# A change to a kernel

A Trainium2 kernel in raw Bass. Each change is traced through the code before it is run; then its result is given, and at the end why.

## The inputs

From the reference program:

~~~python
kernel_name = 'mk_vit_tower_postln_d1_tok_img768_r4_ac5911'
~~~

The reference program's inputs, by name, type and shape:

~~~text
x: float32 [32, 64, 64, 3]
L0_tok_W: float32 [768, 192]
L0_tok_b: float32 [192]
L0_tok_pos_emb: float32 [16, 192]
L0_attn_Wq: float32 [192, 192]
L0_attn_bq: float32 [192]
L0_attn_Wk: float32 [192, 192]
L0_attn_bk: float32 [192]
L0_attn_Wv: float32 [192, 192]
L0_attn_bv: float32 [192]
L0_attn_Wout: float32 [192, 192]
L0_attn_bout: float32 [192]
L0_ffn_W1: float32 [8, 192, 768]
L0_ffn_b1: float32 [8, 768]
L0_ffn_W2: float32 [8, 768, 192]
L0_ffn_b2: float32 [8, 192]
L0_ffn_Wr: float32 [192, 8]
L0_ffn_br: float32 [8]
~~~

## The kernel

This version passes the check below. Parts that the changes do not touch are left out, as marked.

~~~python
from contextlib import ExitStack
import concourse.bass as bass
from concourse import mybir
F32 = mybir.dt.float32
F32R = mybir.dt.float32r
U32 = mybir.dt.uint32
ALU = mybir.AluOpType
ACT = mybir.ActivationFunctionType
AX = mybir.AxisListType.X
P = 128
PATCH = 16
CHANNELS = 3
HEADS = 12
TOP_K = 2
LN_EPS = 1e-5
BANK = 512
WARM_START = 10
WARM_SCORES = (4, 4, 4, 4)
WARM_ATTEND = 0
WARM_EXTRACT = 7
WARM_NORM = 6
WARM_COPY = 5
def build(nc, x, tok_w, tok_b, pos, wq, bq, wk, bk, wv, bv, wout, bout, w1, b1, w2, b2, wr, br, out):
    IMGS, SIDE = x.shape[0], x.shape[1]
    E = tok_w.shape[1]
    NP = SIDE // PATCH
    PATCHES = NP * NP
    TOKENS = IMGS * PATCHES
    PATCH_DIM = PATCH * PATCH * CHANNELS
    RUN = PATCH * CHANNELS
    KC = PATCH_DIM // P
    HD = E // HEADS
    EH = E // 2
    PAIR = 2 * HD
    RT = P // PAIR
    EA, EB = P, E - P
    EXPERTS, HID = w1.shape[0], w1.shape[2]
    HT = HID // P
    HALF = TOKENS // 2
    SCALE = float(HD) ** -0.5
    AS = NP * 2 * IMGS
    SC = [2 * AS, 2 * AS, AS, AS]
    assert NP * IMGS == P and KC * P == PATCH_DIM and 2 * EB == P and PAIR == IMGS and RT == NP
    assert HEADS * HD == E and EB == 2 * PAIR
    assert EXPERTS == 8 and TOKENS == BANK and NP == 4 and HT == 6
    W1A, W1B = slice(0, HID), slice(HID, 2 * HID)
    with ExitStack() as ctx:
        def sb(name, shape, dt=F32):
            return ctx.enter_context(nc.sbuf_tensor(name, shape, dt))
        def sem(name):
            return ctx.enter_context(nc.semaphore(name))
        low = ctx.enter_context(nc.psum_tensor("banks_0_3", [P, 4, BANK], F32))
        high = ctx.enter_context(nc.psum_tensor("banks_4_7", [P, 4, BANK], F32))
        bank = [(low if i < 4 else high)[:, i % 4, :] for i in range(8)]
# ... lines 55 to 59 left out
        wT = [sb(f"{n}T", [EH, 2, E]) for n in ("wq", "wk", "wv")]
        wqk_tail = sb("wqk_tail", [EH, 2, 2, EB])
        woutT_a = sb("woutT_a", [EA, E])
        woutT_b = sb("woutT_b", [P, E])
        BROWS = EXPERTS * HT + 3
        QA, KA, QKB = range(EXPERTS * HT, BROWS)
# ... lines 66 to 81 left out
        hT = sb("hT", [EH, 2, TOKENS])
# ... lines 83 to 108 left out
        first = sb("first", [P, NP, EXPERTS])
# ... lines 110 to 119 left out
        part = sb("part", [P, NP, E])
        y2 = sb("y2", [P, NP, E])
        y_out = sb("y_out", [P, NP, E])
        def stage(scope):
            return lambda name, shape: scope.enter_context(nc.sbuf_tensor(name, shape, F32))
# ... lines 125 to 130 left out
        with ExitStack() as attention:
            of = stage(attention)
            q_a = of("q_a", [P, TOKENS])
            q_b = of("q_b", [EB, TOKENS])
            k_exp_a = of("k_exp_a", [P, PATCHES, 2, IMGS])
            k_exp_b = of("k_exp_b", [EB, PATCHES, 2, IMGS])
            shifted = [of(f"shifted{i}", [P, c]) for i, c in enumerate(SC)]
            expd = [of(f"expd{i}", [P, c]) for i, c in enumerate(SC)]
            prob = [of(f"prob{i}", [P, c]) for i, c in enumerate(SC)]
# ... lines 140 to 143 left out
        RAW = 3
        h_raw = [sb(f"h_raw{i}", [P, TOKENS]) for i in range(RAW)]
        h_hi = [sb(f"h_hi{i}", [P, HT, TOKENS], F32R) for i in range(2)]
        h_lo = [sb(f"h_lo{i}", [P, HT, TOKENS], F32R) for i in range(2)]
        x_in = [sem(f"x_in{i}") for i in range(2)]
        bias_in = sem("bias_in")
        w_in = [sem(f"w_in{i}") for i in range(4)]
        tokw_in = [sem(f"tokw_in{i}") for i in range(2)]
# ... lines 152 to 160 left out
        tp_full = sem("tp_full")
        tp_act = sem("tp_act")
        tp_dve = sem("tp_dve")
        pack_ready = sem("pack_ready")
        h_done = sem("h_done")
        h_dve = sem("h_dve")
        hb_ready = sem("hb_ready")
        qk_done = sem("qk_done")
        v_done = sem("v_done")
        q_ready = sem("q_ready")
        k_ready = sem("k_ready")
        v_raw_ready = sem("v_raw_ready")
        v_ready = sem("v_ready")
        score_done = sem("score_done")
# ... lines 175 to 180 left out
        probT_ready = sem("probT_ready")
        attn_done = sem("attn_done")
# ... lines 183 to 196 left out
        xlo_ready = sem("xlo_ready")
# ... lines 198 to 214 left out
        y2_ready = sem("y2_ready")
        out_ready = sem("out_ready")
        x_src = x.rearrange("b (hp i) w c -> hp b (i w c)", hp=NP)
        x_half = xin.shape[1] // 2
        x_runs = xin[:, :].rearrange("p (s i wp r) -> p s wp i r", s=2, i=PATCH // 2, wp=NP)
        x_pack_runs = x_pack[:, :, :].rearrange("p wp (s i r) -> p s wp i r", s=2, i=PATCH // 2)
        tokw_src = tok_w.rearrange("(c p) e -> p c e", p=P)
        out_dst = out.rearrange("b (hp wp) e -> wp hp b e", hp=NP)
        w2_src = w2.rearrange("e (t p) d -> e p t d", p=P)
        T_X = [0, 1, 2, 5, 6, 7]
        T_WQ, T_WK, T_BIAS, T_H, T_WV, T_WOUT = 3, 4, 8, 9, 11, 12
        def wait_item_slot(pe, n):
            if n >= 4:
                pe.wait_ge(tp_dve if n % 2 else tp_act, (n - 4) // 2 + 1)
        def tile_bank(t, par):
            return (t + 2 * par) % 4
        ORDER = [("up", 0), ("up", 1), ("down", 0), ("up", 2), ("down", 1), ("up", 3), ("up", 4),
                 ("down", 2), ("up", 5), ("down", 3)]
        LAST_ORDER = [("up", 0), ("up", 1), ("down", 0), ("up", 2), ("down", 1), ("up", 3), ("up", 4),
                      ("up", 5), ("down", 2), ("down", 3)]
        def by_patch(a):
            return a.rearrange("p (wp hp q) -> p hp wp q", wp=NP, hp=NP)
        block = ctx.enter_context(nc.Block())
        @block.sync
        def _(sp):
            for half in range(2):
                cols = slice(x_half * half, x_half * (half + 1))
                sp.dma_start(xin[:, cols], x_src[:, :, cols]) \
                    .then_inc(x_in[half], 16)
                chunks = slice(KC // 2 * half, KC // 2 * (half + 1))
                sp.dma_start(tokw_sb[:, chunks, :], tokw_src[:, chunks, :]).then_inc(tokw_in[half], 16)
            sp.dma_start(bias_rows[0:EXPERTS * HT, :],
                         b1.rearrange("e (t p) -> (e t) p", p=P)).then_inc(bias_in, 16)
            for row, src in ((QA, bq), (KA, bk)):
                src = src.unsqueeze(0)
                sp.dma_start(bias_rows[row:row + 1, :], src[:, 0:EA]).then_inc(bias_in, 16)
                half = slice(EB * (row - QA), EB * (row - QA + 1))
                sp.dma_start(bias_rows[QKB:QKB + 1, half], src[:, EA:E]).then_inc(bias_in, 16)
            for n, w in ((2, wv), (3, wout)):
                sp.dma_start(w_nat[n][:, :, :], w.rearrange("(c p) e -> p c e", p=EH)) \
                    .then_inc(w_in[n], 16)
            def load_w1(e, slot):
                sp.dma_start(raw1[slot][:, W1A], w1[e, 0:EA, :]).then_inc(raw1_in[slot], 16)
                for half in range(2):
                    sp.dma_start(raw1[slot][EB * half:EB * (half + 1), W1B], w1[e, EA:E, :]) \
                        .then_inc(raw1_in[slot], 16)
            def load_w2(e, slot):
                sp.dma_start(raw2[slot][:, :, :], w2_src[e]).then_inc(raw2_in[slot], 16)
            for e in range(2):
                load_w1(e, e)
                load_w2(e, e)
            with sp.Fori(0, (EXPERTS - 2) // 2) as i:
                for j in range(2):
                    e = i * 2 + j
                    sp.wait_ge(w1_lo_ready, i * 4 + 2 * (j + 1))
                    load_w1(e + 2, j)
                    sp.wait_ge(w2_lo_ready, i * 2 + (j + 1))
                    load_w2(e + 2, j)
            for wp in range(NP):
                sp.wait_ge(out_ready, wp + 1)
                sp.dma_start(out_dst[wp], y_out[:, wp, :]) \
                    .then_inc(out_done, 16)
            sp.wait_ge(out_done, 16 * NP)
        @block.gpsimd
        def _(pool):
            steps = [0]
            def chain(ins):
                steps[0] += 1
                ins.then_inc(pool_step, 1)
                pool.wait_ge(pool_step, steps[0])
# ... lines 285 to 314 left out
            def split_w1(slot, e):
                pool.wait_ge(w1_hi_ready, e + 1)
                nc.gpsimd.tensor_tensor(w1_lo[slot][:, :], raw1[slot][:, W1A],
                                        w1_hi[slot][:, W1A].bitcast(F32), ALU.subtract) \
                    .then_inc(w1_lo_ready, 1)
                pool.wait_ge(w1_lo_ready, e * 2 + 1)
                tail = w1_hi[slot][EB:P, W1B]
                nc.gpsimd.tensor_tensor(tail, raw1[slot][EB:P, W1B], tail.bitcast(F32),
                                        ALU.subtract).then_inc(w1_lo_ready, 1)
                pool.wait_ge(w1_lo_ready, e * 2 + 2)
            def split_w2(slot, e):
                pool.wait_ge(w2_hi_ready, e + 1)
                nc.gpsimd.tensor_tensor(w2_s[slot][:, :, 1, :], raw2[slot][:, :, :],
                                        w2_s[slot][:, :, 0, :].bitcast(F32), ALU.subtract) \
                    .then_inc(w2_lo_ready, 1)
            pool.wait_ge(pos_in, 16 * (NP + 1))
            nc.gpsimd.tensor_tensor(pos_bias[:, :, :], pos_bc[:, :, :],
                                    tokb_bc[:, :].unsqueeze(1).broadcast_to([P, NP, E]),
                                    ALU.add).then_inc(pos_ready, 1)
            pool.wait_ge(small_in, 16 * 6)
            pool.wait_ge(h_dve, NP)
            nc.gpsimd.tensor_tensor(h_bout[:, :, :], h_tok[:, :, :],
                                    bout_bc[:, :].unsqueeze(1).broadcast_to([P, NP, E]),
                                    ALU.add).then_inc(hb_ready, 1)
            split_w1(0, 0)
            pool.wait_ge(v_raw_ready, NP)
            nc.gpsimd.tensor_tensor(v_tok[:, :, :], v_raw[:, :, :],
                                    bv_bc[:, :].unsqueeze(1).broadcast_to([P, NP, E]),
                                    ALU.add).then_inc(v_ready, 1)
            for r in range(RT):
                pool.wait_ge(sinv, r + 1)
                nc.gpsimd.tensor_tensor(
                    prob[r][:, :].rearrange("p (a k) -> p a k", k=IMGS),
# ... lines 348 to 358 left out
        def _(act):
            for n, w in enumerate((wq, wk)):
                act.dma_start(w_nat[n][:, :, :], w.rearrange("(c p) e -> p c e", p=EH)) \
                    .then_inc(w_in[n], 16)
            def take_item(n, dst, src):
                act.wait_ge(tp_full, n + 1)
                nc.scalar.copy(dst, src).then_inc(tp_act, 1)
            def pack(half):
                act.wait_ge(x_in[half], 16)
                nc.scalar.copy(x_pack_runs[:, half, 3], x_runs[:, half, 3]).then_inc(pack_ready, 1)
            pack(0)
            take_item(0, xT[:, 0, :], bank[0])
            take_item(2, xT[:, 2, :], bank[2])
            pack(1)
            act.wait_ge(tp_full, T_WK + 1)
            nc.scalar.copy(wqk_tail[:, :, 1, :], bank[0][0:EH, 0:2 * E]
                           .rearrange("p (c e) -> p c e", c=2)[:, :, EA:E])
# ... lines 376 to 378 left out
            take_item(T_H + 1, hT[:, 1, :], bank[(T_H + 1) % 4][0:EH, :])
            act.wait_ge(tp_full, T_WOUT + 1)
            nc.scalar.copy(woutT_b[:, :], bank[T_WOUT % 4][:, E:2 * E])
            take_item(T_WOUT, woutT_a[:, :], bank[T_WOUT % 4][:, 0:E])
            act.wait_ge(qk_done, 2)
            nc.scalar.activation(q_a[:, :], bank[0], ACT.Identity,
                                 bias=bias_cols[:, QA:QA + 1]).then_inc(q_ready, 1)
            act.wait_ge(qk_done, 3)
            nc.scalar.activation(q_b[:, :], bank[2][0:EB, :], ACT.Identity,
                                 bias=bias_cols[0:EB, QKB:QKB + 1]).then_inc(q_ready, 1)
            for wp in range(NP):
                act.wait_ge(v_done, wp + 1)
                nc.scalar.copy(v_raw[:, wp, :], bank[4 + wp][:, 0:E]).then_inc(v_raw_ready, 1)
            for r in range(RT):
                act.wait_ge(ssub, r + 1)
                nc.scalar.activation(expd[r][:, :], shifted[r][:, :], ACT.Exp,
                                     scale=SCALE).then_inc(sexp, 1)
            act.wait_ge(attn_done, 1)
            tail = low[0:EB, :, 0:AS].rearrange("p hp (wp h q) -> p hp wp h q", h=2, q=IMGS)
            for h in range(2):
# ... lines 399 to 412 left out
            def gelu(tile, n, b1_col, par, h_free):
                act.wait_ge(s1_done, n + 1)
                bias = bias_cols[:, bass.ds(b1_col, 1)]
                src = bank[tile_bank(tile, par)][:, :]
                if h_free is not None:
                    h_free()
                nc.scalar.activation(h_raw[tile % RAW][:, :], src, ACT.Gelu, bias=bias) \
                    .then_inc(gelu_done, 1)
                nc.scalar.activation(h_hi[par][:, tile, :], src, ACT.Gelu, bias=bias) \
                    .then_inc(gelu_done, 1)
            for t in range(HT):
                def free(t=t):
                    if t >= RAW:
                        act.wait_ge(h_lo_ready, t - RAW + 1)
# ... lines 427 to 429 left out
            def up_step(e, par_next):
                for t in range(HT):
                    n = e * HT + (HT + t)
                    def free(t=t, n=n):
                        act.wait_ge(h_lo_ready, n - (RAW - 1))
                        if t == 0:
                            act.wait_ge(acc_ready, e * NP + NP)
                    gelu(t, n, n, par_next, free)
# ... lines 438 to 446 left out
        def _(dve):
            def take_item(n, dst, src):
                dve.wait_ge(tp_full, n + 1)
                nc.vector.tensor_copy(dst, src).then_inc(tp_dve, 1)
            nc.vector.memset(acc[:, :, :, :], 0.0).then_inc(acc_ready, NP)
            dve.wait_ge(ident_ready, 1)
            def hi_w1(slot, landed):
                dve.wait_ge(raw1_in[slot], landed)
                nc.vector.tensor_copy(w1_hi[slot][:, :], raw1[slot][:, :]).then_inc(w1_hi_ready, 1)
            def hi_w2(slot, landed):
                dve.wait_ge(raw2_in[slot], landed)
                nc.vector.tensor_copy(w2_s[slot][:, :, 0, :], raw2[slot][:, :, :]) \
                    .then_inc(w2_hi_ready, 1)
            def pack(half):
                dve.wait_ge(x_in[half], 16)
                for wp in range(3):
                    nc.vector.tensor_copy(x_pack_runs[:, half, wp], x_runs[:, half, wp]) \
                        .then_inc(pack_ready, 1)
            pack(0)
            take_item(1, xT[:, 1, :], bank[1])
            dve.wait_ge(tp_full, T_WQ + 1)
            nc.vector.tensor_copy(wqk_tail[:, :, 0, :], bank[3][0:EH, 0:2 * E]
                                  .rearrange("p (c e) -> p c e", c=2)[:, :, EA:E])
            take_item(T_WQ, wT[0][:, :, :].rearrange("p c e -> p (c e)"), bank[3][0:EH, 0:2 * E])
            pack(1)
            take_item(5, xT[:, 3, :], bank[1])
            take_item(7, xT[:, 5, :], bank[3])
            dve.wait_ge(pos_ready, 1)
# ... lines 475 to 482 left out
            dve.wait_ge(masks_ready, 1)
            dve.wait_ge(tp_act, T_BIAS // 2 + 1)
            def expand_k(dst, src, rows, col):
                for h in range(2):
                    ins = nc.vector.tensor_scalar(dst[:, :, h, :],
                                                  src.rearrange("p (a k) -> p a k", k=IMGS),
                                                  bias_cols[rows, col:col + 1],
                                                  is_head[rows, h:h + 1], ALU.add, ALU.mult)
                ins.then_inc(k_ready, 1)
            dve.wait_ge(qk_done, 1)
            expand_k(k_exp_a, bank[1], slice(0, P), KA)
            dve.wait_ge(qk_done, 3)
            dve.wait_ge(q_ready, 2)
            expand_k(k_exp_b, bank[2][EB:P, :], slice(EB, P), QKB)
            def shift(r):
                scores = bank[r][:, 0:SC[r]].rearrange("p (a k) -> p a k", k=IMGS)
                dve.wait_ge(score_done, r + 1)
                nc.vector.tensor_reduce(row_max[r][:, :], scores, AX, ALU.max).then_inc(smax, 1)
                dve.wait_ge(smax, r + 1)
                nc.vector.tensor_tensor(
                    shifted[r][:, :].rearrange("p (a k) -> p a k", k=IMGS), scores,
                    row_max[r][:, :].unsqueeze(2).broadcast_to([P, SC[r] // IMGS, IMGS]),
                    ALU.subtract).then_inc(ssub, 1)
            def invert(r):
                dve.wait_ge(sexp, r + 1)
                nc.vector.tensor_reduce(row_sum[r][:, :],
                                        expd[r][:, :].rearrange("p (a k) -> p a k", k=IMGS),
                                        AX, ALU.add).then_inc(ssum, 1)
                dve.wait_ge(ssum, r + 1)
                nc.vector.reciprocal(row_inv[r][:, :], row_sum[r][:, :]).then_inc(sinv, 1)
            def turn(r):
                dve.wait_ge(prob_ready, r + 1)
                nc.vector.transpose(probT[r][:, :], prob[r][:, :]).then_inc(probT_ready, 1)
            shift(0)
            shift(1)
            invert(0)
            shift(2)
            invert(1)
            turn(0)
            shift(3)
            invert(2)
            turn(1)
            invert(3)
            turn(2)
            turn(3)
            both = high[:, :, 0:AS].rearrange("p hp (wp h q) -> p hp wp h q", h=2, q=IMGS)
            dve.wait_ge(attn_done, 2)
            def first_head(wp):
                nc.vector.tensor_scalar(by_patch(attn_first[:, :])[:, :, wp, :],
                                        both[:, :, wp, 0, :], is_head[:, 0:1], None,
                                        ALU.mult).then_inc(attn_step, 1)
            def second_head(wp):
                dve.wait_ge(attn_step, wp + 1)
                nc.vector.scalar_tensor_tensor(
                    out=by_patch(attnT_a[:, :])[:, :, wp, :], in0=both[:, :, wp, 1, :],
                    scalar=is_head[:, 1:2], in1=by_patch(attn_first[:, :])[:, :, wp, :],
                    op0=ALU.mult, op1=ALU.add).then_inc(attnT_ready, 1)
# ... lines 540 to 546 left out
            def add1(wp):
                dve.wait_ge(proj_done, wp + 1)
                nc.vector.tensor_tensor(y1[:, wp, :], bank[wp][:, 0:E], h_bout[:, wp, :],
                                        ALU.add).then_inc(y1_ready, 1)
            def moments(y, y_sem, wp, norm):
                dve.wait_ge(y_sem, wp + 1)
                nc.vector.bn_stats(stats[:, wp, :], y[:, wp, :]).then_inc(stats_ready, 1)
                dve.wait_ge(stats_ready, NP * norm + wp + 1)
                nc.vector.bn_aggr(mv[:, wp, :], stats[:, wp, :]).then_inc(mv_ready, 1)
            def scale(dst, y, wp, norm):
                dve.wait_ge(ln_std, NP * norm + wp + 1)
                nc.vector.reciprocal(rstd[:, wp:wp + 1], std[:, wp:wp + 1]).then_inc(rstd_ready, 1)
                dve.wait_ge(rstd_ready, NP * norm + wp + 1)
                return nc.vector.tensor_scalar(dst[:, wp, :], y[:, wp, :], mv[:, wp, 0:1],
                                               rstd[:, wp:wp + 1], ALU.subtract, ALU.mult)
# ... lines 562 to 584 left out
            def rt_step(ins, wait=True):
                rt_count[0] += 1
                ins.then_inc(rt, 1)
                if wait:
                    dve.wait_ge(rt, rt_count[0])
            def by_tile(a):
                return a.unsqueeze(2).broadcast_to([P, NP, EXPERTS])
            def h_split(t, par, gelus):
                dve.wait_ge(gelu_done, gelus)
                nc.vector.tensor_tensor(h_lo[par][:, t, :], h_raw[t % RAW][:, :],
                                        h_hi[par][:, t, :].bitcast(F32), ALU.subtract) \
                    .then_inc(h_lo_ready, 1)
# ... lines 597 to 635 left out
            def add_b2(e, wp):
                add_b2_after(e, wp, e * NP + (wp + 1))
            def add_b2_after(e, wp, count):
                dve.wait_ge(rest_ready, count)
                nc.vector.scalar_tensor_tensor(
                    out=rest[:, wp, :], in0=b2_bc[:, bass.ds(e, 1), :].rearrange("p a e -> p (a e)"),
                    scalar=gate[:, wp, bass.ds(e, 1)], in1=rest[:, wp, :],
                    op0=ALU.mult, op1=ALU.add).then_inc(rest_ready, 1)
            def combine(e, wp):
                dve.wait_ge(s2_done, e * NP + (wp + 1))
                dve.wait_ge(acc_ready, e * NP + (wp + 1))
                nc.vector.scalar_tensor_tensor(
                    out=acc[:, wp, :, :].rearrange("p a e -> p (a e)"), in0=bank[4 + wp][:, 0:2 * E],
                    scalar=gate[:, wp, bass.ds(e, 1)],
                    in1=acc[:, wp, :, :].rearrange("p a e -> p (a e)"),
                    op0=ALU.mult, op1=ALU.add).then_inc(acc_ready, 1)
            def fold(wp):
                done = (EXPERTS - 1) * NP + 2 * wp
                add_b2_after(EXPERTS - 1, wp, done + 1)
                dve.wait_ge(rest_ready, done + 2)
                for half in range(2):
                    dve.wait_ge(acc_ready, (EXPERTS - 1) * NP + wp + 1)
                    if half:
                        dve.wait_ge(folded, 2 * wp + 1)
                    nc.vector.tensor_tensor(rest[:, wp, :], rest[:, wp, :], acc[:, wp, half, :],
                                            ALU.add).then_inc(folded, 1)
            def step(e, par, landed1, landed2, last=False):
                if landed1 is not None:
                    hi_w1(par, landed1)
                hi_w2(1 - par, landed2)
                for kind, k in LAST_ORDER if last else ORDER:
                    if kind == "up":
                        h_split(k, 1 - par, (e * HT + (HT + k + 1)) * 2)
                    else:
                        combine(e, k)
                        if last:
                            add_b2_after(e, k, e * NP + NP + 2 * k)
                            fold(k)
                        else:
                            add_b2(e, k)
# ... lines 676 to 680 left out
            def invert_std(wp):
                dve.wait_ge(ln_std, NP + wp + 1)
                nc.vector.reciprocal(rstd[:, wp:wp + 1], std[:, wp:wp + 1]).then_inc(rstd_ready, 1)
            def finish(wp):
                dve.wait_ge(rstd_ready, NP + wp + 1)
                nc.vector.tensor_scalar(y_out[:, wp, :], y2[:, wp, :], mv[:, wp, 0:1],
                                        rstd[:, wp:wp + 1], ALU.subtract, ALU.mult) \
                    .then_inc(out_ready, 1)
# ... lines 689 to 706 left out
        def _(pe):
            def item(n, outs_ins):
                wait_item_slot(pe, n)
                for o, i_ in outs_ins:
                    k = i_.shape[0]
                    mm = pe.transpose(o, i_, ident[0:k, 0:k])
                mm.then_inc(tp_full, 1)
            pe.wait_ge(ident_ready, 1)
            def warm(n, b=bank[7], row=0):
                for _ in range(n):
                    pe.matmul(b[row:P, BANK - P:BANK], ident[:, row:P], ident[:, :],
                              start=True, stop=True)
            warm(WARM_START)
            def turn_w(n, w):
                pe.wait_ge(w_in[w], 16)
                item(n, [(bank[n % 4][0:EH, E * ci + EH * co:E * ci + EH * (co + 1)],
                          w_nat[w][:, co, EH * ci:EH * (ci + 1)]) for ci in range(2) for co in range(2)])
            def turn_x(c):
                item(T_X[c], [(bank[T_X[c] % 4][:, P * wp:P * (wp + 1)],
                               x_pack[:, wp, P * c:P * (c + 1)]) for wp in range(NP)])
            def embed(c):
                n = T_X[c]
                pe.wait_ge(tp_dve if n % 2 else tp_act, n // 2 + 1)
                for wp in range(NP):
                    mm = pe.matmul(bank[4 + wp][:, 0:E], xT[:, c, P * wp:P * (wp + 1)],
                                   tokw_sb[:, c, :], start=(c == 0), stop=(c == KC - 1))
                    if c == KC - 1:
                        mm.then_inc(h_done, 1)
            pe.wait_ge(pack_ready, NP)
            turn_x(0)
            turn_x(1)
            turn_x(2)
            pe.wait_ge(tokw_in[0], 16)
            embed(0)
            embed(1)
            turn_w(T_WQ, 0)
            embed(2)
            turn_w(T_WK, 1)
            pe.wait_ge(pack_ready, 2 * NP)
            turn_x(3)
            turn_x(4)
            turn_x(5)
            pe.wait_ge(tokw_in[1], 16)
            embed(3)
# ... lines 751 to 769 left out
            pe.wait_ge(tp_dve, T_H // 2 + 1)
            pe.wait_ge(tp_act, (T_H + 1) // 2 + 1)
            for w in (1, 0):
                if w == 0:
                    pe.wait_ge(tp_act, T_WOUT // 2 + 1)
                for ci in range(2):
                    mm = pe.matmul(bank[w], wT[w][:, ci, 0:EA], hT[:, ci, :],
                                   start=(ci == 0), stop=(ci == 1))
                mm.then_inc(qk_done, 1)
            for ci in range(2):
                mm = pe.matmul(bank[2], wqk_tail[:, ci, :, :].rearrange("p a e -> p (a e)"),
                               hT[:, ci, :], start=(ci == 0), stop=(ci == 1))
            mm.then_inc(qk_done, 1)
            pe.wait_ge(tp_dve, T_WV // 2 + 1)
            for wp in range(NP):
                for ci in range(2):
                    mm = pe.matmul(bank[4 + wp][:, 0:E], hT[:, ci, P * wp:P * (wp + 1)],
                                   wT[2][:, ci, :], start=(ci == 0), stop=(ci == 1))
                mm.then_inc(v_done, 1)
            pe.wait_ge(q_ready, 2)
            pe.wait_ge(k_ready, 2)
            for r in range(RT):
                rows = slice(PAIR * r, PAIR * (r + 1))
                for wp in range(NP):
                    for hp in range(NP):
                        a = wp * NP + hp
                        mm = pe.matmul(bank[r][IMGS * hp:IMGS * (hp + 1),
                                               2 * IMGS * wp:2 * IMGS * (wp + 1)],
                                  q_a[rows, IMGS * a:IMGS * (a + 1)],
                                  k_exp_a[rows, a, :, :].rearrange("p h k -> p (h k)"),
                                  start=True, stop=True)
                for wp in range(NP if r < 2 else 0):
                    for hp in range(NP):
                        a = wp * NP + hp
                        at = AS + 2 * IMGS * wp
                        mm = pe.matmul(bank[r][IMGS * hp:IMGS * (hp + 1), at:at + 2 * IMGS],
                                       q_b[rows, IMGS * a:IMGS * (a + 1)],
                                       k_exp_b[rows, a, :, :].rearrange("p h k -> p (h k)"),
                                       start=True, stop=True)
                mm.then_inc(score_done, 1)
                if r == 0:
                    pe.wait_ge(v_raw_ready, 1)
                warm(WARM_SCORES[r], bank[4])
            pe.wait_ge(v_ready, 1)
            def attend(r):
                pe.wait_ge(probT_ready, r + 1)
                for wp in range(NP):
                    cols = slice(2 * IMGS * wp, 2 * IMGS * (wp + 1))
                    for hp in range(NP):
                        rows = slice(IMGS * hp, IMGS * (hp + 1))
                        mm = pe.matmul(bank[4 + hp][PAIR * r:PAIR * (r + 1), cols],
                                       v_tok[rows, wp, PAIR * r:PAIR * (r + 1)],
                                       probT[r][rows, cols], start=True, stop=True)
                return mm
            def attend_tail(r):
                for wp in range(NP):
                    cols = slice(2 * IMGS * wp, 2 * IMGS * (wp + 1))
                    at = AS + 2 * IMGS * wp
                    for hp in range(NP):
                        rows = slice(IMGS * hp, IMGS * (hp + 1))
                        mm = pe.matmul(bank[hp][PAIR * r:PAIR * (r + 1), cols],
                                       v_tok[rows, wp, EA + PAIR * r:EA + PAIR * (r + 1)],
                                       probT[r][rows, at:at + 2 * IMGS], start=True, stop=True)
                return mm
            attend(0)
            warm(WARM_ATTEND, bank[4])
            attend(1)
            pe.wait_ge(ssub, RT)
            attend_tail(0)
            warm(WARM_ATTEND, bank[4])
            attend_tail(1).then_inc(attn_done, 1)
            attend(2)
            warm(WARM_ATTEND, bank[4])
            attend(3).then_inc(attn_done, 1)
            warm(WARM_EXTRACT, bank[0], EB)
            for wp in range(NP):
# ... lines 846 to 861 left out
            def router_logits():
                pe.wait_ge(x_copied, 2)
                for wp in range(NP):
                    tok = slice(P * wp, P * (wp + 1))
                    dst = bank[6][:, EXPERTS * wp:EXPERTS * (wp + 1)]
                    pe.matmul(dst, xa[:, tok], wr_a[:, :], start=True, stop=False)
                    mm = pe.matmul(dst, xb[0:EB, tok], wr_b[:, :], start=False, stop=True)
                mm.then_inc(logit_done, 1)
            def up(t, par, first=False):
                b = bank[tile_bank(t, par)][:, :]
                cols = slice(P * t, P * (t + 1))
                tail = slice(HID + P * t, HID + P * (t + 1))
                pe.matmul(b, w1_hi[par][:, cols], xa_hi[:, :], start=True, stop=False)
                pe.matmul(b, w1_lo[par][:, cols], xa_hi[:, :], start=False, stop=False)
                pe.matmul(b, w1_hi[par][:, tail], xb_hi[:, :], start=False, stop=False)
                if first:
                    pe.wait_ge(xlo_ready, 2)
                pe.matmul(b, w1_hi[par][:, cols], xa_lo[:, :], start=False, stop=False)
                pe.matmul(b, w1_hi[par][:, tail], xb_lo[:, :], start=False, stop=True) \
                    .then_inc(s1_done, 1)
            def down(wp, par):
                tok = slice(P * wp, P * (wp + 1))
                def hi(t, start=False, stop=False):
                    return pe.matmul(bank[4 + wp][:, 0:2 * E], h_hi[par][:, t, tok],
                                     w2_s[par][:, t, :, :].rearrange("p a e -> p (a e)"),
                                     start=start, stop=stop, skip_group_check=True)
                hi(0, start=True)
                for t in range(HT):
                    pe.matmul(bank[4 + wp][:, 0:E], h_lo[par][:, t, tok], w2_s[par][:, t, 0, :],
                              start=False, stop=False, skip_group_check=True)
                    if t > 0:
                        mm = hi(t, stop=(t == HT - 1))
                mm.then_inc(s2_done, 1)
            pe.wait_ge(xa_hi_ready, 1)
            pe.wait_ge(xb_hi_ready, 1)
            pe.wait_ge(w1_lo_ready, 2)
            for t in range(HT):
                if t >= 4:
                    pe.wait_ge(gelu_done, 2 * (t - 4 + 1))
                up(t, 0, first=(t == 0))
                if t == 3:
                    router_logits()
            def step(e, par, order=ORDER):
                for kind, k in order:
                    if kind == "up":
                        if k == 0:
                            pe.wait_ge(w1_lo_ready, e * 2 + 4)
                        pe.wait_ge(gelu_done, (e * HT + (HT + k - 3)) * 2)
                        up(k, 1 - par)
                    else:
                        if k == 0:
                            pe.wait_ge(w2_lo_ready, e + 1)
                            pe.wait_ge(h_lo_ready, e * HT + HT)
                        pe.wait_ge(acc_ready, e * NP + (k + 1))
                        down(k, par)
# ... lines 917 to 925 left out
_INS = ["x", "L0_tok_W", "L0_tok_b", "L0_tok_pos_emb", "L0_attn_Wq", "L0_attn_bq", "L0_attn_Wk",
        "L0_attn_bk", "L0_attn_Wv", "L0_attn_bv", "L0_attn_Wout", "L0_attn_bout", "L0_ffn_W1",
        "L0_ffn_b1", "L0_ffn_W2", "L0_ffn_b2", "L0_ffn_Wr", "L0_ffn_br"]
def kernel(**inputs):
# ... lines 930 to 934 left out
    for name in _INS:
        a = np.ascontiguousarray(inputs[name])
        arrays[f"in_{name}_dram"] = a
        args.append(nc.dram_tensor(f"in_{name}_dram", a.shape, mybir.dt.from_np(a.dtype),
                                   kind="ExternalInput").ap())
    images, side = inputs["x"].shape[0], inputs["x"].shape[1]
    shape = (images, (side // PATCH) ** 2, inputs["L0_tok_W"].shape[1])
    out = nc.dram_tensor("out_0_dram", shape, F32, kind="ExternalOutput").ap()
# ... lines 943 to 946 left out
~~~

## The check

Each version is built for the chip and then run in the instruction-level simulator with its race detector on. The run must end, and the outputs must be finite and agree with the reference within bounds. A version can fail by a data race, a semaphore race, a deadlock, NaN or inf, wrong values, a read of memory that it has not written, or a refusal by the build. The simulator fills memory that was never written with NaN and refuses most reads of bytes that still belong to an earlier tile.

## Change 1, to the kernel above

~~~diff
--- before.py
+++ after.py
@@ -15,8 +15,7 @@
 LN_EPS = 1e-5
 BANK = 512
 WARM_START = 10
-WARM_SCORES = (4, 4, 4, 4)
-WARM_ATTEND = 0
+WARM_SCORES = (4, 4)
 WARM_EXTRACT = 7
 WARM_NORM = 6
 WARM_COPY = 5
@@ -39,11 +38,12 @@
     HALF = TOKENS // 2
     SCALE = float(HD) ** -0.5
     AS = NP * 2 * IMGS
-    SC = [2 * AS, 2 * AS, AS, AS]
+    SC = [AS, AS, 2 * AS, 2 * AS]
     assert NP * IMGS == P and KC * P == PATCH_DIM and 2 * EB == P and PAIR == IMGS and RT == NP
     assert HEADS * HD == E and EB == 2 * PAIR
     assert EXPERTS == 8 and TOKENS == BANK and NP == 4 and HT == 6
     W1A, W1B = slice(0, HID), slice(HID, 2 * HID)
+    QUARTERS = 4
     with ExitStack() as ctx:
         def sb(name, shape, dt=F32):
             return ctx.enter_context(nc.sbuf_tensor(name, shape, dt))
@@ -131,9 +131,9 @@
         with ExitStack() as attention:
             of = stage(attention)
             q_a = of("q_a", [P, TOKENS])
-            q_b = of("q_b", [EB, TOKENS])
+            q_b = of("q_b", [P, TOKENS])
             k_exp_a = of("k_exp_a", [P, PATCHES, 2, IMGS])
-            k_exp_b = of("k_exp_b", [EB, PATCHES, 2, IMGS])
+            k_exp_b = of("k_exp_b", [P, PATCHES, 2, IMGS])
             shifted = [of(f"shifted{i}", [P, c]) for i, c in enumerate(SC)]
             expd = [of(f"expd{i}", [P, c]) for i, c in enumerate(SC)]
             prob = [of(f"prob{i}", [P, c]) for i, c in enumerate(SC)]
@@ -145,7 +145,7 @@
         h_raw = [sb(f"h_raw{i}", [P, TOKENS]) for i in range(RAW)]
         h_hi = [sb(f"h_hi{i}", [P, HT, TOKENS], F32R) for i in range(2)]
         h_lo = [sb(f"h_lo{i}", [P, HT, TOKENS], F32R) for i in range(2)]
-        x_in = [sem(f"x_in{i}") for i in range(2)]
+        x_in = [sem(f"x_in{i}") for i in range(QUARTERS)]
         bias_in = sem("bias_in")
         w_in = [sem(f"w_in{i}") for i in range(4)]
         tokw_in = [sem(f"tokw_in{i}") for i in range(2)]
@@ -161,7 +161,7 @@
         tp_full = sem("tp_full")
         tp_act = sem("tp_act")
         tp_dve = sem("tp_dve")
-        pack_ready = sem("pack_ready")
+        pack_ready = [sem(f"pack_ready{i}") for i in range(QUARTERS)]
         h_done = sem("h_done")
         h_dve = sem("h_dve")
         hb_ready = sem("hb_ready")
@@ -215,14 +215,16 @@
         y2_ready = sem("y2_ready")
         out_ready = sem("out_ready")
         x_src = x.rearrange("b (hp i) w c -> hp b (i w c)", hp=NP)
-        x_half = xin.shape[1] // 2
-        x_runs = xin[:, :].rearrange("p (s i wp r) -> p s wp i r", s=2, i=PATCH // 2, wp=NP)
-        x_pack_runs = x_pack[:, :, :].rearrange("p wp (s i r) -> p s wp i r", s=2, i=PATCH // 2)
+        x_part = xin.shape[1] // QUARTERS
+        x_runs = xin[:, :].rearrange("p (s i wp r) -> p s wp i r", s=QUARTERS, i=PATCH // QUARTERS,
+                                      wp=NP)
+        x_pack_runs = x_pack[:, :, :].rearrange("p wp (s i r) -> p s wp i r", s=QUARTERS,
+                                                  i=PATCH // QUARTERS)
         tokw_src = tok_w.rearrange("(c p) e -> p c e", p=P)
         out_dst = out.rearrange("b (hp wp) e -> wp hp b e", hp=NP)
         w2_src = w2.rearrange("e (t p) d -> e p t d", p=P)
-        T_X = [0, 1, 2, 5, 6, 7]
-        T_WQ, T_WK, T_BIAS, T_H, T_WV, T_WOUT = 3, 4, 8, 9, 11, 12
+        T_X = [0, 3, 2, 5, 6, 7]
+        T_WQ, T_WK, T_BIAS, T_H, T_WV, T_WOUT = 1, 4, 8, 9, 11, 12
         def wait_item_slot(pe, n):
             if n >= 4:
                 pe.wait_ge(tp_dve if n % 2 else tp_act, (n - 4) // 2 + 1)
@@ -237,12 +239,18 @@
         block = ctx.enter_context(nc.Block())
         @block.sync
         def _(sp):
-            for half in range(2):
-                cols = slice(x_half * half, x_half * (half + 1))
-                sp.dma_start(xin[:, cols], x_src[:, :, cols]) \
-                    .then_inc(x_in[half], 16)
+            def load_x(part):
+                cols = slice(x_part * part, x_part * (part + 1))
+                sp.dma_start(xin[:, cols], x_src[:, :, cols]).then_inc(x_in[part], 16)
+            def load_tokw(half):
                 chunks = slice(KC // 2 * half, KC // 2 * (half + 1))
                 sp.dma_start(tokw_sb[:, chunks, :], tokw_src[:, chunks, :]).then_inc(tokw_in[half], 16)
+            load_x(0)
+            load_tokw(0)
+            load_x(1)
+            load_x(2)
+            load_tokw(1)
+            load_x(3)
             sp.dma_start(bias_rows[0:EXPERTS * HT, :],
                          b1.rearrange("e (t p) -> (e t) p", p=P)).then_inc(bias_in, 16)
             for row, src in ((QA, bq), (KA, bk)):
@@ -337,7 +345,7 @@
                                     bout_bc[:, :].unsqueeze(1).broadcast_to([P, NP, E]),
                                     ALU.add).then_inc(hb_ready, 1)
             split_w1(0, 0)
-            pool.wait_ge(v_raw_ready, NP)
+            pool.wait_ge(v_raw_ready, 2)
             nc.gpsimd.tensor_tensor(v_tok[:, :, :], v_raw[:, :, :],
                                     bv_bc[:, :].unsqueeze(1).broadcast_to([P, NP, E]),
                                     ALU.add).then_inc(v_ready, 1)
@@ -363,13 +371,15 @@
             def take_item(n, dst, src):
                 act.wait_ge(tp_full, n + 1)
                 nc.scalar.copy(dst, src).then_inc(tp_act, 1)
-            def pack(half):
-                act.wait_ge(x_in[half], 16)
-                nc.scalar.copy(x_pack_runs[:, half, 3], x_runs[:, half, 3]).then_inc(pack_ready, 1)
+            def pack(part):
+                act.wait_ge(x_in[part], 16)
+                nc.scalar.copy(x_pack_runs[:, part, 3], x_runs[:, part, 3]).then_inc(pack_ready[part], 1)
             pack(0)
             take_item(0, xT[:, 0, :], bank[0])
+            pack(1)
+            pack(2)
             take_item(2, xT[:, 2, :], bank[2])
-            pack(1)
+            pack(3)
             act.wait_ge(tp_full, T_WK + 1)
             nc.scalar.copy(wqk_tail[:, :, 1, :], bank[0][0:EH, 0:2 * E]
                            .rearrange("p (c e) -> p c e", c=2)[:, :, EA:E])
@@ -384,11 +394,12 @@
             nc.scalar.activation(q_a[:, :], bank[0], ACT.Identity,
                                  bias=bias_cols[:, QA:QA + 1]).then_inc(q_ready, 1)
             act.wait_ge(qk_done, 3)
-            nc.scalar.activation(q_b[:, :], bank[2][0:EB, :], ACT.Identity,
+            nc.scalar.activation(q_b[EB:P, :], bank[6][0:EB, :], ACT.Identity,
                                  bias=bias_cols[0:EB, QKB:QKB + 1]).then_inc(q_ready, 1)
-            for wp in range(NP):
-                act.wait_ge(v_done, wp + 1)
-                nc.scalar.copy(v_raw[:, wp, :], bank[4 + wp][:, 0:E]).then_inc(v_raw_ready, 1)
+            for w in range(2):
+                act.wait_ge(v_done, w + 1)
+                nc.scalar.copy(v_raw[:, 2 * w:2 * w + 2, :].rearrange("p a e -> p (a e)"),
+                               bank[4 + w][:, 0:2 * E]).then_inc(v_raw_ready, 1)
             for r in range(RT):
                 act.wait_ge(ssub, r + 1)
                 nc.scalar.activation(expd[r][:, :], shifted[r][:, :], ACT.Exp,
@@ -457,18 +468,20 @@
                 dve.wait_ge(raw2_in[slot], landed)
                 nc.vector.tensor_copy(w2_s[slot][:, :, 0, :], raw2[slot][:, :, :]) \
                     .then_inc(w2_hi_ready, 1)
-            def pack(half):
-                dve.wait_ge(x_in[half], 16)
+            def pack(part):
+                dve.wait_ge(x_in[part], 16)
                 for wp in range(3):
-                    nc.vector.tensor_copy(x_pack_runs[:, half, wp], x_runs[:, half, wp]) \
-                        .then_inc(pack_ready, 1)
+                    nc.vector.tensor_copy(x_pack_runs[:, part, wp], x_runs[:, part, wp]) \
+                        .then_inc(pack_ready[part], 1)
             pack(0)
-            take_item(1, xT[:, 1, :], bank[1])
+            pack(1)
             dve.wait_ge(tp_full, T_WQ + 1)
-            nc.vector.tensor_copy(wqk_tail[:, :, 0, :], bank[3][0:EH, 0:2 * E]
+            nc.vector.tensor_copy(wqk_tail[:, :, 0, :], bank[1][0:EH, 0:2 * E]
                                   .rearrange("p (c e) -> p c e", c=2)[:, :, EA:E])
-            take_item(T_WQ, wT[0][:, :, :].rearrange("p c e -> p (c e)"), bank[3][0:EH, 0:2 * E])
-            pack(1)
+            take_item(T_WQ, wT[0][:, :, :].rearrange("p c e -> p (c e)"), bank[1][0:EH, 0:2 * E])
+            pack(2)
+            take_item(3, xT[:, 1, :], bank[3])
+            pack(3)
             take_item(5, xT[:, 3, :], bank[1])
             take_item(7, xT[:, 5, :], bank[3])
             dve.wait_ge(pos_ready, 1)
@@ -484,7 +497,7 @@
             dve.wait_ge(tp_act, T_BIAS // 2 + 1)
             def expand_k(dst, src, rows, col):
                 for h in range(2):
-                    ins = nc.vector.tensor_scalar(dst[:, :, h, :],
+                    ins = nc.vector.tensor_scalar(dst[rows, :, h, :],
                                                   src.rearrange("p (a k) -> p a k", k=IMGS),
                                                   bias_cols[rows, col:col + 1],
                                                   is_head[rows, h:h + 1], ALU.add, ALU.mult)
@@ -493,7 +506,7 @@
             expand_k(k_exp_a, bank[1], slice(0, P), KA)
             dve.wait_ge(qk_done, 3)
             dve.wait_ge(q_ready, 2)
-            expand_k(k_exp_b, bank[2][EB:P, :], slice(EB, P), QKB)
+            expand_k(k_exp_b, bank[6][EB:P, :], slice(EB, P), QKB)
             def shift(r):
                 scores = bank[r][:, 0:SC[r]].rearrange("p (a k) -> p a k", k=IMGS)
                 dve.wait_ge(score_done, r + 1)
@@ -516,12 +529,12 @@
             shift(0)
             shift(1)
             invert(0)
+            invert(1)
             shift(2)
-            invert(1)
             turn(0)
             shift(3)
+            turn(1)
             invert(2)
-            turn(1)
             invert(3)
             turn(2)
             turn(3)
@@ -732,18 +745,20 @@
                                    tokw_sb[:, c, :], start=(c == 0), stop=(c == KC - 1))
                     if c == KC - 1:
                         mm.then_inc(h_done, 1)
-            pe.wait_ge(pack_ready, NP)
+            pe.wait_ge(pack_ready[0], NP)
             turn_x(0)
-            turn_x(1)
-            turn_x(2)
+            turn_w(T_WQ, 0)
             pe.wait_ge(tokw_in[0], 16)
             embed(0)
+            pe.wait_ge(pack_ready[1], NP)
+            turn_x(2)
+            turn_x(1)
+            embed(2)
             embed(1)
-            turn_w(T_WQ, 0)
-            embed(2)
             turn_w(T_WK, 1)
-            pe.wait_ge(pack_ready, 2 * NP)
+            pe.wait_ge(pack_ready[2], NP)
             turn_x(3)
+            pe.wait_ge(pack_ready[3], NP)
             turn_x(4)
             turn_x(5)
             pe.wait_ge(tokw_in[1], 16)
@@ -777,39 +792,38 @@
                                    start=(ci == 0), stop=(ci == 1))
                 mm.then_inc(qk_done, 1)
             for ci in range(2):
-                mm = pe.matmul(bank[2], wqk_tail[:, ci, :, :].rearrange("p a e -> p (a e)"),
+                mm = pe.matmul(bank[6], wqk_tail[:, ci, :, :].rearrange("p a e -> p (a e)"),
                                hT[:, ci, :], start=(ci == 0), stop=(ci == 1))
             mm.then_inc(qk_done, 1)
+            def scores(r):
+                rows = slice(PAIR * r, PAIR * (r + 1))
+                for q, k_exp, at in ((q_a, k_exp_a, 0), (q_b, k_exp_b, AS))[0:SC[r] // AS]:
+                    for a in range(PATCHES):
+                        wp, hp = divmod(a, NP)
+                        cols = slice(at + 2 * IMGS * wp, at + 2 * IMGS * (wp + 1))
+                        mm = pe.matmul(bank[r][IMGS * hp:IMGS * (hp + 1), cols],
+                                       q[rows, IMGS * a:IMGS * (a + 1)],
+                                       k_exp[rows, a, :, :].rearrange("p h k -> p (h k)"),
+                                       start=True, stop=True)
+                mm.then_inc(score_done, 1)
+            pe.wait_ge(q_ready, 1)
+            pe.wait_ge(k_ready, 1)
+            scores(0)
+            scores(1)
             pe.wait_ge(tp_dve, T_WV // 2 + 1)
             for wp in range(NP):
                 for ci in range(2):
-                    mm = pe.matmul(bank[4 + wp][:, 0:E], hT[:, ci, P * wp:P * (wp + 1)],
+                    mm = pe.matmul(bank[4 + wp // 2][:, E * (wp % 2):E * (wp % 2 + 1)],
+                                   hT[:, ci, P * wp:P * (wp + 1)],
                                    wT[2][:, ci, :], start=(ci == 0), stop=(ci == 1))
-                mm.then_inc(v_done, 1)
+                if wp % 2:
+                    mm.then_inc(v_done, 1)
             pe.wait_ge(q_ready, 2)
             pe.wait_ge(k_ready, 2)
-            for r in range(RT):
-                rows = slice(PAIR * r, PAIR * (r + 1))
-                for wp in range(NP):
-                    for hp in range(NP):
-                        a = wp * NP + hp
-                        mm = pe.matmul(bank[r][IMGS * hp:IMGS * (hp + 1),
-                                               2 * IMGS * wp:2 * IMGS * (wp + 1)],
-                                  q_a[rows, IMGS * a:IMGS * (a + 1)],
-                                  k_exp_a[rows, a, :, :].rearrange("p h k -> p (h k)"),
-                                  start=True, stop=True)
-                for wp in range(NP if r < 2 else 0):
-                    for hp in range(NP):
-                        a = wp * NP + hp
-                        at = AS + 2 * IMGS * wp
-                        mm = pe.matmul(bank[r][IMGS * hp:IMGS * (hp + 1), at:at + 2 * IMGS],
-                                       q_b[rows, IMGS * a:IMGS * (a + 1)],
-                                       k_exp_b[rows, a, :, :].rearrange("p h k -> p (h k)"),
-                                       start=True, stop=True)
-                mm.then_inc(score_done, 1)
-                if r == 0:
-                    pe.wait_ge(v_raw_ready, 1)
-                warm(WARM_SCORES[r], bank[4])
+            scores(2)
+            warm(WARM_SCORES[0])
+            scores(3)
+            warm(WARM_SCORES[1])
             pe.wait_ge(v_ready, 1)
             def attend(r):
                 pe.wait_ge(probT_ready, r + 1)
@@ -822,24 +836,23 @@
                                        probT[r][rows, cols], start=True, stop=True)
                 return mm
             def attend_tail(r):
+                pair = r - 2
                 for wp in range(NP):
                     cols = slice(2 * IMGS * wp, 2 * IMGS * (wp + 1))
                     at = AS + 2 * IMGS * wp
                     for hp in range(NP):
                         rows = slice(IMGS * hp, IMGS * (hp + 1))
-                        mm = pe.matmul(bank[hp][PAIR * r:PAIR * (r + 1), cols],
-                                       v_tok[rows, wp, EA + PAIR * r:EA + PAIR * (r + 1)],
+                        mm = pe.matmul(bank[hp][PAIR * pair:PAIR * (pair + 1), cols],
+                                       v_tok[rows, wp, EA + PAIR * pair:EA + PAIR * (pair + 1)],
                                        probT[r][rows, at:at + 2 * IMGS], start=True, stop=True)
                 return mm
             attend(0)
-            warm(WARM_ATTEND, bank[4])
             attend(1)
+            attend(2)
             pe.wait_ge(ssub, RT)
-            attend_tail(0)
-            warm(WARM_ATTEND, bank[4])
-            attend_tail(1).then_inc(attn_done, 1)
-            attend(2)
-            warm(WARM_ATTEND, bank[4])
+            attend_tail(2)
+            pe.wait_ge(probT_ready, RT)
+            attend_tail(3).then_inc(attn_done, 1)
             attend(3).then_inc(attn_done, 1)
             warm(WARM_EXTRACT, bank[0], EB)
             for wp in range(NP):
@@ -867,18 +880,23 @@
                     pe.matmul(dst, xa[:, tok], wr_a[:, :], start=True, stop=False)
                     mm = pe.matmul(dst, xb[0:EB, tok], wr_b[:, :], start=False, stop=True)
                 mm.then_inc(logit_done, 1)
-            def up(t, par, first=False):
-                b = bank[tile_bank(t, par)][:, :]
+            def up_hi(t, par):
+                b = bank[tile_bank(t, par)]
                 cols = slice(P * t, P * (t + 1))
                 tail = slice(HID + P * t, HID + P * (t + 1))
                 pe.matmul(b, w1_hi[par][:, cols], xa_hi[:, :], start=True, stop=False)
                 pe.matmul(b, w1_lo[par][:, cols], xa_hi[:, :], start=False, stop=False)
                 pe.matmul(b, w1_hi[par][:, tail], xb_hi[:, :], start=False, stop=False)
-                if first:
-                    pe.wait_ge(xlo_ready, 2)
+            def up_lo(t, par):
+                b = bank[tile_bank(t, par)]
+                cols = slice(P * t, P * (t + 1))
+                tail = slice(HID + P * t, HID + P * (t + 1))
                 pe.matmul(b, w1_hi[par][:, cols], xa_lo[:, :], start=False, stop=False)
                 pe.matmul(b, w1_hi[par][:, tail], xb_lo[:, :], start=False, stop=True) \
                     .then_inc(s1_done, 1)
+            def up(t, par):
+                up_hi(t, par)
+                up_lo(t, par)
             def down(wp, par):
                 tok = slice(P * wp, P * (wp + 1))
                 def hi(t, start=False, stop=False):
@@ -895,10 +913,15 @@
             pe.wait_ge(xa_hi_ready, 1)
             pe.wait_ge(xb_hi_ready, 1)
             pe.wait_ge(w1_lo_ready, 2)
-            for t in range(HT):
+            up_hi(0, 0)
+            up_hi(1, 0)
+            pe.wait_ge(xlo_ready, 2)
+            up_lo(0, 0)
+            up_lo(1, 0)
+            for t in range(2, HT):
                 if t >= 4:
                     pe.wait_ge(gelu_done, 2 * (t - 4 + 1))
-                up(t, 0, first=(t == 0))
+                up(t, 0)
                 if t == 3:
                     router_logits()
             def step(e, par, order=ORDER):
~~~

### Trace

1. Hunks in order.
- `WARM_SCORES` becomes a pair and `WARM_ATTEND` goes.
- `SC` becomes [AS, AS, 2AS, 2AS]. `QUARTERS = 4` is new.
- `q_b` and `k_exp_b` grow to 128 partitions.
- `x_in` and `pack_ready` become four semaphores each; x views split in quarters.
- `T_X` = [0,3,2,5,6,7], `T_WQ` = 1.
- SP loads x in four parts.
- Pool waits `v_raw_ready` 2.
- ACT: packs reordered, `q_b[EB:P]` read from bank 6, V copied as two 384-column pieces.
- DVE: packs and takes reordered, tail k from bank 6, softmax order changed.
- PE: transposes reordered, tail product in bank 6, `scores(0)`, `scores(1)` ahead of V, V in banks 4 and 5, warm-ups in bank 7, `attend_tail` for r = 2, 3, `up` split in two.

2. Sizes. E = 192, EB = 64, HD = 16, PAIR = IMGS = 32, AS = 256. The row of `x_pack` per wp has 768 columns, so a quarter holds 4·48 = 192. `xin` has 16·64·3 = 3072 columns, and `x_part` = 768 = 4·4·48, matching the view. Chunk 0 is columns 0–127, quarter 0. Chunk 1 is 128–255, quarters 0 and 1. Chunk 2 is 256–383, quarter 1. Chunk 3 is 384–511, quarter 2. Chunk 4 is 512–639, quarters 2 and 3. Chunk 5 is in quarter 3. PE waits `pack_ready[0]` before chunk 0, `[1]` before chunks 2 and 1, `[2]` before 3, `[3]` before 4 and 5. Each semaphore receives 3 from DVE and 1 from ACT, equal to NP = 4. Covered.

3. Does the item counter remain true? PE issues items 0 (x0), 1 (WQ), 2 (x2), 3 (x1), 4 (WK), 5, 6, 7, so `tp_full` follows item number. DVE takes 1, 3, 5, 7; ACT takes 0, 2 and onward. `embed(2)` waits `tp_act` ≥ 2, after item 2. `embed(1)` has n = 3 and waits `tp_dve` ≥ 2, after item 3. Item 4 on bank 0 waits `tp_act` ≥ 1; item 5 on bank 1 waits `tp_dve` ≥ 1, incremented by the WQ take, behind the `wqk_tail` copy on the same FIFO engine. `embed(0)` still has start first and chunk 5 stop last. The destinations hold: `take_item(3, xT[:, 1, :], bank[3])` is chunk 1, bank 3 = 3 % 4.

4. Can the front deadlock? ACT does pack 0, take 0, pack 1, pack 2, take 2, pack 3. Item 2 needs quarter 1 only, already packed. DVE does packs 0 and 1, then WQ (`tp_full` ≥ 2, which needs quarter 0 and the weight DMA), pack 2, take 3 (`tp_full` ≥ 4), pack 3. PE reaches item 3 without quarter 2 or 3. Item 5 needs quarter 2, packed by DVE before take 3 and by ACT before take 2. No cycle.

5. Bank 6 for the tail product. It held embedding results for wp = 2, read to form `h_tok`. Those DVE lines are partly left out; the hT items are transposes of h, and PE waits `tp_dve` ≥ 5 and `tp_act` ≥ 6 before these products. The old V product wrote the same bank with `h` consumed by the same chain. Readers: ACT takes [0:64] on `qk_done` 3, DVE takes [64:128] after `q_ready` 2. Both are finished before PE passes `q_ready` 2 and `k_ready` 2, ahead of attend, which writes bank 6 next.

6. Partitions. `q_b[EB:P]` from bank partitions 0–63 moves 64 upward; the old k tail moved 64 downward, and each operand starts on a quadrant boundary. The k result lands on 64–127. `scores(2)` reads rows 64:96 and `scores(3)` rows 96:128, all written. The lower halves are never read, since `[0:SC[r] // AS]` gives only the first triple for r = 0, 1. Tail pair 0 sits at r = 2, and `pair = r - 2` picks the v columns EA+0 and EA+32 and output rows 0:32 and 32:64, inside ACT's `low[0:EB...]`.

7. Early scores. `scores(0)` overwrites bank 0, read by the q_a activation, closed by `q_ready` ≥ 1; `scores(1)` overwrites bank 1, read by both `expand_k` instructions, closed by `k_ready` ≥ 1, carried by the second. Bank 2 was last item 10, waited through `tp_act` ≥ 6. Bank 3 was item 11, waited by `tp_dve` ≥ 6, ahead of `scores(3)`. Within bank r only row tile r writes, so the Trainium skill's PSUM warning about different row tiles in one bank × quadrant is not met.

8. V. Bank 4 gets wp = 0 at 0:192 and wp = 1 at 192:384. The second start clears bits over the bank, as the skill's PSUM page says, but the first group has stopped and its data stays. `v_done` rises to 1 and 2; ACT reads 384 columns of bank 4, then 5, all written. `v_raw_ready` 2 then covers all four wp. The removed wait `v_raw_ready` ≥ 1 protected bank 4 from warm-ups; these now go to bank 7, columns 384:512, where V no longer lives. Attend into banks 4 and 5 is behind `v_ready`.

9. Softmax order. `score_done`, `smax`, `ssub`, `ssum`, `sinv`, `prob_ready` all advance with r in 0,1,2,3. `invert(1)` needs `sexp` 2, so ACT must pass `v_done` 2; PE supplies that after q_ready 1 and k_ready 1, without DVE's `invert`. `turn(0)` needs Pool's prob 0, needing `v_raw_ready` 2 and `sinv` 1. `shift(2)` and `shift(3)` need scores that PE issues with no wait on probabilities. No cycle.

10. Tail attention. Banks 0–3 are overwritten after `ssub` ≥ 4, so all four shifts have read. probT[2] is complete by the wait in `attend(2)`; probT[3] by `probT_ready` ≥ 4. `attn_done` becomes 1 at the end of both tails and 2 after `attend(3)`, in completion order since matmuls complete in program order. Row tile hp writes bank hp or 4+hp only.

11. Space. The two enlarged buffers already reserved their bytes on all partitions, and the sum of SC is unchanged at 1536 columns. The writes of `shifted[0]` and `shifted[1]` can now come earlier, before V; V reads `hT` and `wT`, allocated outside the attention scope. The stage at lines 125–130 and the remaining attention buffers at lines 140–143 are left out.

12. `up_hi(1, 0)` writes bank 1 before `xlo_ready` 2. Does a low-part computation still read bank 1? Its producer is in left-out lines. Projection reads of banks 0–3 by `add1` precede the last of the x transposes, hence `xa_hi_ready`. Which bank holds the transposed x is not printed, so the question stays open. The sums themselves are intact: banks 0 and 1 are separate groups, and `s1_done` still rises for tile 0 then 1.

13. Weighing. Printed lines close counts, banks, partitions and waits. The riskiest printed new access is `scores(0)` and `scores(1)` over banks 0 and 1, closed by `pe.wait_ge(q_ready, 1)` and `pe.wait_ge(k_ready, 1)`. The residual doubt is bank 1 in step 12, a possible data race. The forecast is a pass.

Verdict before the run: it passes the check (chance of passing: 82 in 100).

### Result

The version passed the check.

## Why change 1 passed

A near version failed with a semaphore race:

~~~text
SemaphoreRace: DVE (I-518) increments semaphore 125:pack_ready from 4 to 5 and is not ordered after PE (I-1065)'s wait for it >= 4, which can be met by Activation (I-237) (incremented it to 4) and also by this update: on hardware the wait may pass after either.
~~~

From that version to this one:

~~~diff
--- before.py
+++ after.py
@@ -162,5 +162,5 @@
         tp_act = sem("tp_act")
         tp_dve = sem("tp_dve")
-        pack_ready = sem("pack_ready")
+        pack_ready = [sem(f"pack_ready{i}") for i in range(QUARTERS)]
         h_done = sem("h_done")
         h_dve = sem("h_dve")
@@ -374,5 +374,5 @@
             def pack(part):
                 act.wait_ge(x_in[part], 16)
-                nc.scalar.copy(x_pack_runs[:, part, 3], x_runs[:, part, 3]).then_inc(pack_ready, 1)
+                nc.scalar.copy(x_pack_runs[:, part, 3], x_runs[:, part, 3]).then_inc(pack_ready[part], 1)
             pack(0)
             take_item(0, xT[:, 0, :], bank[0])
@@ -473,5 +473,5 @@
                 for wp in range(3):
                     nc.vector.tensor_copy(x_pack_runs[:, part, wp], x_runs[:, part, wp]) \
-                        .then_inc(pack_ready, 1)
+                        .then_inc(pack_ready[part], 1)
             pack(0)
             pack(1)
@@ -746,10 +746,10 @@
                     if c == KC - 1:
                         mm.then_inc(h_done, 1)
-            pe.wait_ge(pack_ready, NP)
+            pe.wait_ge(pack_ready[0], NP)
             turn_x(0)
             turn_w(T_WQ, 0)
             pe.wait_ge(tokw_in[0], 16)
             embed(0)
-            pe.wait_ge(pack_ready, 2 * NP)
+            pe.wait_ge(pack_ready[1], NP)
             turn_x(2)
             turn_x(1)
@@ -757,7 +757,7 @@
             embed(1)
             turn_w(T_WK, 1)
-            pe.wait_ge(pack_ready, 3 * NP)
+            pe.wait_ge(pack_ready[2], NP)
             turn_x(3)
-            pe.wait_ge(pack_ready, 4 * NP)
+            pe.wait_ge(pack_ready[3], NP)
             turn_x(4)
             turn_x(5)
~~~

The riskiest place is the hand-over of packed x from two producers to PE. DVE now runs `pack(0)` then `pack(1)` with no PE-dependent wait between them, while ACT contributes one copy per quarter.

In the near version all quarters share one `pack_ready`. The message has ACT bring it to 4 and DVE then bring it from 4 to 5, unordered after PE's wait for 4. The DVE update is likely the first copy of `pack(1)`. Three DVE copies of quarter 0 plus that one also make 4, so PE could pass before ACT wrote `x_pack_runs[:, 0, 3]` and transpose an unwritten slice. That ordering was not run.

Here `.then_inc(pack_ready[part], 1)` gives each quarter its own semaphore. It receives exactly 3 + 1 = 4 increments, so `pe.wait_ge(pack_ready[0], NP)` needs all four, and no later increment can meet it. The same holds for the other three quarters.

The original kernel shared one semaphore safely. `take_item(1, ...)` on DVE and `take_item(0, ...)` on ACT stood before `pack(1)`, and their `tp_full` waits are met only after PE passed its wait for 4. Its second wait, for 8, was for the final total.

The deciding rule lies behind the message: an increment that a wait did not count, but by which the wait can also be met, must be ordered after the wait or after the increments that the wait counted.

On a chip. No chip run of this version is shown, and a pass in the simulator leaves that open.

The trace in hindsight. The forecast was right. Step 2 decided it by counting 3 increments from DVE and 1 from ACT on each quarter's semaphore, equal to `NP`. It did not say that a shared counter would race once `pack(0)` and `pack(1)` run back to back, and step 13 named `scores(0)` and `scores(1)` as the riskiest access instead. The pass settles, for the simulator, step 12's doubt over bank 1 before `xlo_ready`. Step 5 rested partly on left-out lines that read the embedding banks, and steps 11 and 12 also noted left-out lines.

To carry over. When a load is split into more parts and several engines increment one counter, check that each producer's increments for the next part are ordered after the consumer's wait for the current one, or after all the increments which that wait counts; otherwise look for a separate semaphore per part whose final total equals the awaited value.
